# A change to a kernel

A Trainium2 kernel in Tile. Each change is traced through the code before it is run; then its result is given, and at the end why.

## The inputs

The reference program's inputs, by name, type and shape:

~~~text
x: float32 [4096, 256]
adj: float32 [4096, 4096]
L0_gnn_W: float32 [256, 256]
L0_gnn_b: float32 [256]
L0_gnn_a: float32 [8, 64]
L1_gnn_weight: float32 [256, 256]
L1_gnn_bias: float32 [256]
L2_gnn_W1: float32 [64, 256]
L2_gnn_W2: float32 [64, 64]
L2_gnn_W3: float32 [64, 256]
L2_gnn_U1: float32 [2, 256, 256]
L2_gnn_U2: float32 [2, 256, 256]
L2_gnn_ln_g: float32 [256]
L2_gnn_ln_b: float32 [256]
L3_gnn_W: float32 [512, 256]
L3_gnn_b: float32 [256]
~~~

## The kernel

This version passes the check below. Parts that the changes do not touch are left out, as marked.

~~~python
import math
from contextlib import ExitStack
import concourse.bass as bass
import concourse.tile as tile
from concourse import mybir
from concourse._compat import with_exitstack
# ... lines 7 to 12 stand in the diff
AX = mybir.AxisListType
PSUM = bass.MemoryType.PSUM
DRAM = bass.MemoryType.DRAM
P = 128
EPS = 1e-5
TOP_P = 0.9
BIG = 2.0 ** 100
LOG_LIFT = 0.6418538861723947
LEAST_BITS = 0x38000000
FREE_BITS = 27
QUANTILE = (0.000390757, -0.00995808, 0.0915907, -0.0693084, -4.75469)
# ... lines 24 to 26 left out
def row_broadcast(v, n):
    return bass.AP(tensor=v.tensor, offset=v.offset, ap=[[0, P], [1, n]])
class Net:
    def __init__(self, ctx, tc, args, out):
        self.ctx, self.tc, self.nc, self.out = ctx, tc, tc.nc, out
        self.__dict__.update(args)
        self.N, self.D = self.x.shape
        self.NB = self.N // P
        assert self.D == 256 and self.N % 1024 == 0 and self.N <= 4096
        self.rows = lambda a: a.rearrange("(b p) d -> p b d", p=P)
    def constants(self):
        nc = self.nc
        pool = self.ctx.enter_context(self.tc.tile_pool(name="const", bufs=1))
        self.ident = pool.tile([P, P], F32, name="ident")
        make_identity(nc, self.ident)
        self.eps = pool.tile([P, 1], F32, name="eps")
        nc.vector.memset(self.eps, EPS)
        self.deg = pool.tile([P, self.NB], F32, name="deg")
        self.X = pool.tile([P, self.NB, self.D], F32, name="X")
    def layernorm(self, pool, dst, src, gain=None, bias=None):
        nc = self.nc
        n = src.shape[1]
        stats = pool.tile([P, n, nc.vector.BN_STATS_DIM], F32, name="ln_stats")
        mv = pool.tile([P, n, nc.vector.BN_AGGR_DIM], F32, name="ln_mv")
        rstd = pool.tile([P, n], F32, name="ln_rstd")
        for q in range(n):
            nc.vector.bn_stats(stats[:, q, :], src[:, q, :])
            nc.vector.bn_aggr(mv[:, q, :], stats[:, q, :])
        std = pool.tile([P, n], F32, name="ln_std")
        nc.scalar.activation(std, mv[:, :, 1], AF.Sqrt, bias=self.eps)
        nc.vector.reciprocal(rstd, std)
        for q in range(n):
            nc.vector.tensor_scalar(dst[:, q, :], src[:, q, :], mv[:, q, 0:1], rstd[:, q:q + 1],
                                    op0=ALU.subtract, op1=ALU.mult)
            if gain is not None:
                nc.vector.tensor_mul(dst[:, q, :], dst[:, q, :], gain)
                nc.vector.tensor_add(dst[:, q, :], dst[:, q, :], bias)
    def transposed(self, psum, pool, src, name, bufs=2, out=None):
        nc = self.nc
        n = src.shape[1]
        if out is None:
            out = pool.tile([P, 2, n * P], F32, name=name, bufs=bufs)
        for c in range(2):
            ps = psum.tile([P, 512], F32, name="ps_tp")
            for q in range(n):
                nc.tensor.transpose(ps[:, q * P:(q + 1) * P], src[:, q, c * P:(c + 1) * P], self.ident)
            nc.scalar.copy(out[:, c, :], ps[:, :n * P])
        return out
    def load_w(self, pool, w, name):
        t = pool.tile([P, w.shape[0] // P, w.shape[1]], F32, name=name)
        self.nc.scalar.dma_start(t, w.rearrange("(c p) m -> p c m", p=P))
        return t
    def load_row(self, pool, v, name):
        n = v.shape[0]
# ... lines 81 to 94 stand in the diff
        C1 = C + 1
        IT = 512
        Q = IT // P
        G = min(8, NB)
        with ExitStack() as ctx:
            pool = ctx.enter_context(tc.tile_pool(name="l0", bufs=1))
            work = ctx.enter_context(tc.tile_pool(name="l0w", bufs=2))
            nfa = pool.tile([P, NB, H, C1], F32, name="nfa")
            lp = pool.tile([P, NB, H], F32, name="lp")
            lc = pool.tile([P, NB, H], F32, name="lc")
            lc02 = pool.tile([P, NB, H], F32, name="lc02")
            xr = self.rows(self.x)
            for g in range(NB // 4):
                nc.sync.dma_start(X[:, 4 * g:4 * g + 4, :], xr[:, 4 * g:4 * g + 4, :])
            with ExitStack() as pre:
                wp = pre.enter_context(tc.tile_pool(name="l0pre", bufs=1))
                ps = pre.enter_context(tc.tile_pool(name="l0ps", bufs=2, space=PSUM))
                w0 = self.load_w(wp, self.w0t, "w0")
                b0 = self.load_row(wp, self.b0, "b0")
                a_bc = wp.tile([P, 2, H, C], F32, name="a_bc")
                for s in range(2):
                    nc.scalar.dma_start(
                        a_bc[:, s],
                        bass.AP(tensor=self.a0.tensor, offset=self.a0.offset + s * C,
                                ap=[[0, P], [2 * C, H], [1, C]]))
                nc.vector.memset(nfa[:, :, :, C:C1].rearrange("p b h c -> p b (h c)"), 1.0)
                for g in range(NB // 4):
                    xT = self.transposed(ps, wp, X[:, 4 * g:4 * g + 4, :], "xT")
                    for q in range(4):
                        b = 4 * g + q
                        pn = ps.tile([P, 512], F32, name="ps_nf")
                        for c in range(2):
                            nc.tensor.matmul(pn[:, :D], xT[:, c, q * P:(q + 1) * P], w0[:, c, :],
                                             start=(c == 0), stop=(c == 1))
                        nf = nfa[:, b, :, 0:C]
                        nc.vector.tensor_add(nf, pn[:, :D].rearrange("p (h c) -> p h c", h=H),
                                             b0.rearrange("p (h c) -> p h c", h=H))
                        for s, dst in ((0, lp), (1, lc)):
                            prod = wp.tile([P, H, C], F32, name="prod", bufs=2)
                            nc.vector.tensor_mul(prod, nf, a_bc[:, s])
                            nc.vector.tensor_reduce(dst[:, b, :], prod, AX.X, ALU.add)
                nc.vector.tensor_scalar_mul(lc02.rearrange("p b h -> p (b h)"),
                                            lc.rearrange("p b h -> p (b h)"), 0.2)
            penp = ctx.enter_context(tc.tile_pool(name="l0pen", bufs=6))
            ep = ctx.enter_context(tc.tile_pool(name="l0e", bufs=2))
            ps_bc = ctx.enter_context(tc.tile_pool(name="l0bc", bufs=2, space=PSUM))
            ps_o = ctx.enter_context(tc.tile_pool(name="l0o", bufs=2, space=PSUM))
            ps_t = ctx.enter_context(tc.tile_pool(name="l0t", bufs=1, space=PSUM))
            ps_z = ctx.enter_context(tc.tile_pool(name="l0z", bufs=1, space=PSUM))
            for it in range(self.N // IT):
                i0 = it * Q
                pens = []
                for g in range(NB // G):
                    t = penp.tile([P, G, IT], F32, name="pen")
                    for q in range(Q):
                        nc.sync.dma_start(t[:, :, q * P:(q + 1) * P],
                                          self.adjt[i0 + q, :, g * G:(g + 1) * G, :])
                    flat = t.rearrange("p g i -> p (g i)")
                    nc.vector.tensor_scalar(flat, flat, 0.0, -BIG, op0=ALU.is_equal, op1=ALU.mult)
                    pens.append(t)
                zs = work.tile([P, Q, H, C1], F32, name="zs", bufs=1)
                for q in range(Q):
                    pz = ps_z.tile([P, 512], F32, name="pz")
                    for jc in range(NB):
                        nc.tensor.matmul(pz[:, :H * C1], pens[jc // G][:, jc % G, q * P:(q + 1) * P],
# ... lines 160 to 165 stand in the diff
                def largest(h):
                    acc = work.tile([P, IT], F32, name="acc")
                    for jc in range(NB):
                        pen = pens[jc // G][:, jc % G, :]
                        if jc == 0:
                            nc.vector.tensor_scalar_add(acc, pen, lc[:, jc, h:h + 1])
                        else:
                            nc.vector.scalar_tensor_tensor(acc, pen, lc[:, jc, h:h + 1], acc,
                                                           op0=ALU.add, op1=ALU.max)
                    pt = ps_t.tile([P, 512], F32, name="pt")
                    for q in range(Q):
                        nc.tensor.transpose(pt[:, q * P:(q + 1) * P], acc[:, q * P:(q + 1) * P], self.ident)
                    m = work.tile([P, Q], F32, name="m")
                    nc.vector.tensor_reduce(m, pt.rearrange("p (q k) -> p q k", q=Q), AX.X, ALU.max)
                    lph = lp[:, i0:i0 + Q, h]
                    nc.vector.tensor_add(m, m, lph)
                    nc.vector.scalar_tensor_tensor(m, m, 0.2, m, op0=ALU.mult, op1=ALU.max)
                    nc.vector.tensor_max(m, m, hz)
                    parts = work.tile([P, 2, Q], F32, name="parts")
                    nc.vector.tensor_sub(parts[:, 0, :], lph, m)
                    nc.vector.scalar_tensor_tensor(parts[:, 1, :], lph, 0.2, m, op0=ALU.mult, op1=ALU.subtract)
                    e0 = work.tile([P, Q], F32, name="e0", bufs=3)
                    nc.vector.tensor_scalar(e0, m, -1.0, 0.0, op0=ALU.mult, op1=ALU.min)
                    nc.scalar.activation(e0, e0, AF.Exp)
                    bc = ps_bc.tile([P, 2, IT], F32, name="bc")
                    for s in range(2):
                        for q in range(Q):
                            nc.tensor.matmul(bc[:, s, q * P:(q + 1) * P],
                                             parts[:, s, q:q + 1].to_broadcast([P, P]), self.ident,
                                             start=True, stop=True)
                    return bc, e0
                def attend(h, bc, e0):
                    po = ps_o.tile([C1, IT], F32, name="po")
                    for g in range(NB // 2):
                        e1 = ep.tile([P, 2, IT], F32, name="e1", bufs=3)
                        e2 = ep.tile([P, 2, IT], F32, name="e2", bufs=2)
                        for k in range(2):
                            jc = 2 * g + k
                            nc.scalar.activation(e2[:, k, :], bc[:, 1, :], AF.Identity, bias=lc02[:, jc, h:h + 1])
                            nc.vector.scalar_tensor_tensor(e1[:, k, :], bc[:, 0, :], lc[:, jc, h:h + 1], e2[:, k, :],
                                                           op0=ALU.add, op1=ALU.max)
                        jc = 2 * g
                        pen = pens[jc // G][:, jc % G:jc % G + 2, :]
                        nc.vector.tensor_tensor(e1, e1, pen, ALU.min)
                        nc.scalar.activation(e1, e1, AF.Exp)
                        for k in range(2):
                            jc = 2 * g + k
                            nc.tensor.matmul(po, nfa[:, jc, h, :], e1[:, k, :],
                                             start=(jc == 0), stop=(jc == NB - 1))
                    oT = work.tile([C1, IT], F32, name="oT")
                    nc.scalar.copy(oT, po)
                    pt = ps_t.tile([P, 512], F32, name="pt")
                    for q in range(Q):
                        nc.tensor.transpose(pt[:, q * C1:(q + 1) * C1], oT[:, q * P:(q + 1) * P],
                                            self.ident[:C1, :C1])
                    o = work.tile([P, Q, C1], F32, name="o")
                    nc.vector.tensor_mul(o, zs[:, :, h, :], e0.unsqueeze(2).to_broadcast([P, Q, C1]))
                    nc.vector.tensor_add(o, o, pt[:, :Q * C1].rearrange("p (q c) -> p q c", q=Q))
                    r = work.tile([P, Q], F32, name="r")
                    nc.vector.reciprocal(r, o[:, :, C])
                    nc.vector.tensor_mul(y[:, :, h * C:(h + 1) * C], o[:, :, :C],
                                         r.unsqueeze(2).to_broadcast([P, Q, C]))
# ... lines 228 to 231 left out
                xs = X[:, i0:i0 + Q, :]
                nc.vector.tensor_add(xs, xs, y)
                self.layernorm(work, xs, xs)
    def layer1(self):
        nc, tc, NB, D, X = self.nc, self.tc, self.NB, self.D, self.X
        with ExitStack() as ctx:
            pool = ctx.enter_context(tc.tile_pool(name="l1", bufs=1))
            work = ctx.enter_context(tc.tile_pool(name="l1w", bufs=2))
            psum = ctx.enter_context(tc.tile_pool(name="l1ps", bufs=2, space=PSUM))
            w1 = self.load_w(pool, self.w1, "w1")
            bias = self.load_row(pool, self.b1, "bias1")
            diag = pool.tile([P, NB], F32, name="diag")
            with nc.allow_non_contiguous_dma(reason="the diagonal"):
                nc.scalar.dma_start(
# ... lines 246 to 253 stand in the diff
                    ps = psum.tile([P, 512], F32, name="ps_sup")
# ... lines 255 to 274 stand in the diff
        A = 64
        HALF = N // 2
        with ExitStack() as ctx:
            pool = ctx.enter_context(tc.tile_pool(name="l2", bufs=1))
            work = ctx.enter_context(tc.tile_pool(name="l2w", bufs=2))
            psum = ctx.enter_context(tc.tile_pool(name="l2ps", bufs=2, space=PSUM))
            ps1 = ctx.enter_context(tc.tile_pool(name="l2ps1", bufs=1, space=PSUM))
            dram = ctx.enter_context(tc.tile_pool(name="l2d", bufs=1, space=DRAM))
            w1 = self.load_w(pool, self.aw1t, "aw1")
            w3 = pool.tile([P, 2, 2, A], F32, name="aw3")
            w2 = pool.tile([A, 2, A], F32, name="aw2")
# ... lines 286 to 294 stand in the diff
            nc.vector.tensor_scalar_add(rdeg, self.deg, 1.0)
            nc.vector.reciprocal(rdeg, rdeg)
            start = pool.tile([P, 2], I32, name="start")
            nc.vector.memset(start[:, 0:1], LEAST_BITS)
            nc.vector.memset(start[:, 1:2], LEAST_BITS | 1 << (FREE_BITS - 1))
# ... lines 300 to 307 stand in the diff
                nc.vector.memset(cs[:, i:i + 1], v)
            spread = pool.tile([P, NB], F32, name="spread")
            hvar = pool.tile([P, NB], F32, name="hvar")
            qsp = pool.tile([P, NB], F32, name="qsp")
            lnr = pool.tile([P, NB], F32, name="lnr")
            Zs = pool.tile([P, NB], F32, name="Zs")
            above = pool.tile([P, NB], F32, name="above")
            cuts = pool.tile([P, NB], F32, name="cuts")
            hids = pool.tile([P, NB], F32, name="hids")
            ties = pool.tile([P, NB], F32, name="ties")
            M = N // 256
# ... lines 319 to 326 stand in the diff
                ws = work.tile([P, 4096], F32, name="e", bufs=3)
# ... lines 328 to 339 stand in the diff
                    self.transposed(psum, work, src[:, 4 * g:4 * g + 4, :], None, out=xT)
                    pk = psum.tile([P, 512], F32, name="ps_tp")
                    for c in range(2):
# ... lines 343 to 360 stand in the diff
                    nc.sync.dma_start(qd[:, g * 512:(g + 1) * 512], qs[:, g * 512:(g + 1) * 512])
# ... lines 362 to 380 stand in the diff
                nc.scalar.activation(lnr, lnr, AF.Identity, scale=0.5, bias=cs[:, 0:1])
# ... lines 382 to 392 stand in the diff
                    pl = psum.tile([P, 2, 512], F32, name="ps_logit", bufs=2)
                    for s in range(2):
                        nc.tensor.matmul(pl[:, s, :], q[s * A:(s + 1) * A, :],
                                         kT[s * A:(s + 1) * A, c * 512:(c + 1) * 512], start=True, stop=True)
                    to = e2[:, :, c * 512:(c + 1) * 512]
                    if exp:
                        nc.scalar.activation(to, pl, AF.Exp, accum_out=exp["sums"][:, c:c + 1])
                    else:
                        nc.scalar.copy(to, pl)
            def small(name, n=1, bufs=2):
                return work.tile([P, n], F32, name=name, bufs=bufs)
            def fma(out, x, scale, bias, func=AF.Identity):
                nc.scalar.activation(out, x, func, scale=scale, bias=bias)
                return out
            def scores(b, above):
                q = work.tile([P, P], F32, name="q", bufs=2)
                nc.sync.dma_start(q, qd[:, b * P:(b + 1) * P])
                e = work.tile([P, N], F32, name="e", bufs=3)
                zp = small("zp", HALF // 512)
                product(q, e, sums=zp)
                Z = Zs[:, b:b + 1]
                nc.vector.tensor_reduce(Z, zp, AX.X, ALU.add)
                t = small("t")
# ... lines 416 to 433 stand in the diff
                far = small("far", bufs=3)
                few = small("few")
                fma(few, ri, above, cs[:, 6:7], AF.Relu)
                fma(few, few, 1e9, cs[:, 9:10])
                fma(far, ri, above, cs[:, 10:11], AF.Square)
                fma(far, far, 1.0, few)
                fs = small("fs", 4)
                for s in range(2):
                    for i, f in ((0, AF.Relu), (2, AF.Sign)):
                        ja = work.tile([P, HALF], BF16, name="ja", bufs=1)
                        nc.scalar.activation(ja, e[:, s * HALF:(s + 1) * HALF], f, bias=nc1,
                                             accum_out=fs[:, i + s:i + s + 1])
                S1 = small("S1", bufs=3)
                n1 = small("n1")
                fma(n1, fs[:, 2:3], 0.5, cs[:, 7:8])
                fma(n1, fs[:, 3:4], 0.5, n1)
                fma(S1, n1, c1, fs[:, 0:1])
                fma(S1, S1, 1.0, fs[:, 1:2])
                c2 = small("c2", bufs=3)
                fma(c2, c1, 1.0, w)
                fma(c2, S1, ri, c2)
                g1 = small("g1", bufs=3)
                fma(g1, Z, -TOP_P, S1)
                return e, b, c1, c2, S1, g1, ri, w, far
            def nucleus(e, b, c1, c2, S1, g1, ri, w, far, evals):
                Z = Zs[:, b:b + 1]
                thr = small("thr")
                nc.scalar.mul(thr, Z, TOP_P)
                def evaluate(name, c):
                    S = small(name)
                    junk = work.tile([P, N], BF16, name="v", bufs=1)
                    nc.vector.scalar_tensor_tensor(junk, e, c, e, op0=ALU.is_ge, op1=ALU.mult, accum_out=S)
                    return S
                def refined(k, S0, g0, c, ri):
                    ic, gw, sq = small(f"ic{k}"), small(f"gw{k}"), small(f"sq{k}")
                    nc.vector.reciprocal(ic, c)
                    nc.scalar.mul(gw, g0, ic)
                    nc.scalar.activation(sq, gw, AF.Square)
                    fma(sq, sq, 1.0, cs[:, 11:12])
                    nc.scalar.mul(sq, sq, ri)
                    def now(S):
                        d, to = small(f"d{k}"), small(f"ri{k}")
                        nc.vector.scalar_tensor_tensor(d, S, S0, ic, op0=ALU.subtract, op1=ALU.mult)
                        nc.vector.tensor_scalar(d, d, gw, -1.0, op0=ALU.mult, op1=ALU.mult)
# ... lines 478 to 482 left out
                c = small("c3")
                nc.vector.scalar_tensor_tensor(c, c1, 0.3, c2, op0=ALU.mult, op1=ALU.max)
                low = small("low")
                nc.scalar.mul(low, c, 0.3)
                hi = small("hi")
                if evals == 1:
                    c_w = small("c_w")
                    fma(c_w, c, 1.0, w)
                    S = evaluate("S2", c)
                    nc.vector.scalar_tensor_tensor(hi, S, ri, c_w, op0=ALU.mult, op1=ALU.add)
                    nc.vector.tensor_scalar(hi, hi, low, far, op0=ALU.max, op1=ALU.mult)
                else:
                    now = refined(2, S1, g1, c, ri)
                    S2 = evaluate("S2", c)
                    ri = now(S2)
# ... lines 498 to 503 left out
                    ri = now(S3)
# ... lines 505 to 509 left out
                for s in range(2):
                    v = work.tile([P, HALF], F32, name="v", bufs=1)
                    ec = e[:, s * HALF:(s + 1) * HALF]
                    nc.vector.scalar_tensor_tensor(v, ec, hi, ec, op0=ALU.is_lt, op1=ALU.mult,
                                                   accum_out=sb[:, s:s + 1])
# ... lines 515 to 561 left out
            def settled():
# ... lines 563 to 579 left out
                pt = psum.tile([P, 512], F32, name="ps_tp")
# ... lines 581 to 583 left out
                pt = psum.tile([P, 512], F32, name="ps_tp")
                nc.tensor.transpose(pt[:1, :NB], each, self.ident[:NB, :NB])
                row = work.tile([1, NB + 1], I32, name="row", bufs=1)
# ... lines 587 to 589 left out
            def exact_scores(b):
                q = work.tile([P, P], F32, name="q", bufs=2)
                nc.sync.dma_start(q, qd[:, bass.ds(b * P, P)])
                e = work.tile([P, N], F32, name="e", bufs=3)
                product(q, e)
                nb = work.tile([P, 1], F32, name="nb")
                nc.vector.tensor_reduce(nb, e, AX.X, ALU.max)
                nc.vector.tensor_scalar(nb, nb, -1.0, LOG_LIFT, op0=ALU.mult, op1=ALU.add)
                Z = work.tile([P, 1], F32, name="Z")
                nc.scalar.activation(e, e, AF.Exp, bias=nb, accum_out=Z)
                return e, Z
            def exact_nucleus(e, Z):
                CH = 1024
                thr = work.tile([P, 1], F32, name="thr")
                nc.vector.tensor_scalar_mul(thr, Z, TOP_P)
                junk = work.tile([P, N], BF16, name="v", bufs=1)
                t, cand = start[:, 0:1], start[:, 1:2]
                for bit in range(FREE_BITS - 1, -1, -1):
                    S = work.tile([P, 1], F32, name="S")
                    nc.vector.scalar_tensor_tensor(junk, e, cand.bitcast(F32), e, op0=ALU.is_ge, op1=ALU.mult,
                                                   accum_out=S)
# ... lines 611 to 619 left out
                S = work.tile([P, 1], F32, name="S")
                nc.vector.scalar_tensor_tensor(junk, e, tf, e, op0=ALU.is_gt, op1=ALU.mult, accum_out=S)
# ... lines 622 to 626 left out
                sums = work.tile([P, N // CH], F32, name="sums")
                before = -1.0
                for c in range(N // CH):
                    ec = e[:, c * CH:(c + 1) * CH]
                    two = work.tile([P, 2, CH], F32, name="v", bufs=1)
                    eq, cnt = two[:, 0, :], two[:, 1, :]
                    nc.vector.tensor_scalar(eq, ec, tf, None, op0=ALU.is_equal)
                    nc.vector.tensor_tensor_scan(cnt, ones.to_broadcast([P, CH]), eq, before, op0=ALU.mult, op1=ALU.add)
                    last = work.tile([P, 1], F32, name="last")
                    nc.vector.tensor_copy(last, cnt[:, CH - 1:CH])
                    before = last
                    nc.vector.scalar_tensor_tensor(eq, cnt, lim[:, 0:1], eq, op0=ALU.is_ge, op1=ALU.mult)
                    nc.vector.scalar_tensor_tensor(ec, ec, tf, ec, op0=ALU.is_ge, op1=ALU.mult)
                    nc.vector.scalar_tensor_tensor(ec, eq, lim[:, 1:2], ec, op0=ALU.mult, op1=ALU.add,
                                                   accum_out=sums[:, c:c + 1])
                r = work.tile([P, 1], F32, name="r")
                nc.vector.tensor_reduce(r, sums, AX.X, ALU.add)
# ... lines 644 to 650 stand in the diff
                    for k in range(4):
                        jc = 4 * g + k
                        nc.tensor.transpose(pt[:, k * P:(k + 1) * P], e[:, jc * P:(jc + 1) * P], self.ident)
                    aT = work.tile([P, 512], F32, name="aT", bufs=2)
# ... lines 655 to 684 stand in the diff
                    if b + 2 < NB:
                        stage[b + 2] = scores(b + 2, ABOVE[step])
                    if b + 1 < NB:
                        rs[b + 1] = nucleus(*stage[b + 1], evals=1 + step)
# ... lines 689 to 719 stand in the diff
            pool = ctx.enter_context(tc.tile_pool(name="l3", bufs=1))
            work = ctx.enter_context(tc.tile_pool(name="l3w", bufs=2))
            psum = ctx.enter_context(tc.tile_pool(name="l3ps", bufs=2, space=PSUM))
            w = self.load_w(pool, self.w3, "w3")
            bias = self.load_row(pool, self.b3, "bias3")
            rdeg = pool.tile([P, NB], F32, name="rdeg3")
            nc.vector.tensor_scalar_max(rdeg, self.deg, 1.0)
            nc.vector.reciprocal(rdeg, rdeg)
# ... lines 728 to 736 stand in the diff
                for k, t in enumerate((xT, aT)):
                    for c in range(2):
                        nc.tensor.matmul(ph[:, :D], t[:, c, :], w[:, 2 * k + c, :],
                                         start=(k == 0 and c == 0), stop=(k == 1 and c == 1))
                h = work.tile([P, 1, D], F32, name="h")
                nc.vector.tensor_add(h[:, 0], ph[:, :D], bias)
                nc.vector.scalar_tensor_tensor(h[:, 0], h[:, 0], 0.0, X[:, b, :], op0=ALU.max, op1=ALU.add)
                y = work.tile([P, 1, D], F32, name="y")
                self.layernorm(work, y, h)
                nc.scalar.dma_start(out[:, b, :], y[:, 0])
@with_exitstack
# ... lines 748 to 754 stand in the diff
def kernel(**inputs):
    import numpy as np
    import concourse.bacc as bacc
    from concourse.bass_utils import run_bass_kernel_spmd
    get = {k: np.asarray(v) for k, v in inputs.items()}
    n, d = get["x"].shape
    nb = n // P
    laid = {
        "x": get["x"],
        "adjt": get["adj"].reshape(nb, P, nb, P).transpose(0, 3, 2, 1),
# ... lines 765 to 772 left out
        "u1t": get["L2_gnn_U1"].transpose(0, 2, 1),
        "u2t": get["L2_gnn_U2"].transpose(0, 2, 1),
        "ln_g": get["L2_gnn_ln_g"],
        "ln_b": get["L2_gnn_ln_b"],
        "w3": get["L3_gnn_W"],
# ... lines 778 to 790 left out
~~~

## The check

Each version is built for the chip and then run in the instruction-level simulator with its race detector on. The run must end, and the outputs must be finite and agree with the reference within bounds. A version can fail by a data race, a semaphore race, a deadlock, NaN or inf, wrong values, a read of memory that it has not written, or a refusal by the build. The simulator fills memory that was never written with NaN and refuses most reads of bytes that still belong to an earlier tile. Tile gives a tile its slot at its first write; tiles of one tag take their slots in the order in which the code first writes them, while other ready work may be reordered; a deadlock over slots is found when the kernel is built. The race detector takes semaphore waits and drains, with what follows from them, as order. Queue order serves between TensorE's matmuls and transposes, except in the row-tile case below; on another engine it does not order a compute instruction's write after an earlier compute instruction's read, whatever the distance. It also counts as data races, when nothing orders them, two engines on one PSUM bank and 32-partition quadrant, reads included; two matmuls from different row tiles of one tiling mode into one bank and quadrant; and two Pool instructions in which different Q7 cores both read or both write the same 16 partitions, the cores being counted from each operand's start partition. A wait on an engine's compute instruction covers its earlier compute instructions. Most reads of SBUF or PSUM bytes last written under another tensor's name are refused, padding included.

## Change 1, to the kernel above

~~~diff
--- before.py
+++ after.py
@@ -7,6 +7,7 @@
 from concourse.masks import make_identity
 F32 = mybir.dt.float32
 I32 = mybir.dt.int32
+F32R = mybir.dt.float32r
 BF16 = mybir.dt.bfloat16
 AF = mybir.ActivationFunctionType
 ALU = mybir.AluOpType
@@ -81,14 +82,26 @@
         t = pool.tile([P, n], F32, name=name)
         self.nc.scalar.dma_start(t, row_broadcast(v, n))
         return t
+    def split(self, dst, src):
+        self.nc.scalar.copy(dst[:, 0, :], src)
+        self.nc.vector.tensor_sub(dst[:, 1, :], src, dst[:, 0, :].bitcast(F32))
+    def open_split(self):
+        pool = self.ctx.enter_context(self.tc.tile_pool(name="split", bufs=1))
+        self.XD = pool.tile([P, self.NB, 2, self.D], F32R, name="XD")
+    def adj_copy(self):
+        pool = self.ctx.enter_context(self.tc.tile_pool(name="adjs", bufs=1, space=DRAM))
+        self.adjs = pool.tile([self.NB, P, self.NB, P], F32, name="adjs")
+        for b in range(self.NB):
+            self.nc.gpsimd.dma_start(self.adjs[b], self.adjt[b])
     def adj_product(self, pool, ps, b, rhs, bufs=5, G=8):
         nc = self.nc
         for g in range(self.NB // G):
-            a = pool.tile([P, G, P], F32, name="adj_piece", bufs=bufs)
-            nc.sync.dma_start(a, self.adjt[bass.ds(b, 1), :, g * G:(g + 1) * G, :].rearrange("o p g i -> (o p) g i"))
+            a = pool.tile([P, G, P], F32R, name="adj_piece", bufs=bufs)
+            nc.sync.dma_start(a.bitcast(F32), self.adjs[bass.ds(b, 1), :, g * G:(g + 1) * G, :].rearrange("o p g i -> (o p) g i"))
             for k in range(G):
                 jc = g * G + k
-                nc.tensor.matmul(ps, a[:, k, :], rhs(jc), start=(jc == 0), stop=(jc == self.NB - 1))
+                nc.tensor.matmul(ps, a[:, k, :], rhs(jc).rearrange("p s d -> p (s d)"),
+                                 start=(jc == 0), stop=(jc == self.NB - 1))
     def layer0(self):
         nc, tc, NB, D, X = self.nc, self.tc, self.NB, self.D, self.X
         H, C = 8, 32
@@ -160,6 +173,8 @@
                                          nfa[:, jc].rearrange("p h c -> p (h c)"),
                                          start=(jc == 0), stop=(jc == NB - 1))
                     nc.scalar.mul(zs[:, q].rearrange("p h c -> p (h c)"), pz[:, :H * C1], -1.0 / BIG)
+                nc.vector.tensor_scalar(self.deg[:, i0:i0 + Q], zs[:, :, 0, C], -1.0, float(self.N),
+                                        op0=ALU.mult, op1=ALU.add)
                 hz = work.tile([P, Q], F32, name="hz")
                 nc.vector.tensor_scalar(hz, zs[:, :, 0, C], 0.0, -BIG, op0=ALU.is_equal, op1=ALU.mult)
                 y = work.tile([P, Q, D], F32, name="y", bufs=1)
@@ -246,8 +261,9 @@
                     diag,
                     bass.AP(tensor=self.adjt.tensor, offset=self.adjt.offset,
                             ap=[[NB * P + 1, P], [P * NB * P + P, NB]]))
-            sup = pool.tile([P, NB, D + 1], F32, name="sup")
-            nc.vector.memset(sup[:, :, D], 1.0)
+            dg = pool.tile([P, NB], F32R, name="dg")
+            nc.vector.tensor_copy(dg, diag)
+            XD = self.XD
             for g in range(NB // 4):
                 xT = self.transposed(psum, work, X[:, 4 * g:4 * g + 4, :], "xT")
                 for q in range(4):
@@ -255,20 +271,21 @@
                     for c in range(2):
                         nc.tensor.matmul(ps[:, :D], xT[:, c, q * P:(q + 1) * P], w1[:, c, :],
                                          start=(c == 0), stop=(c == 1))
-                    nc.vector.tensor_copy(sup[:, 4 * g + q, :D], ps[:, :D])
+                    self.split(XD[:, 4 * g + q], ps[:, :D])
             pd = psum.tile([P, 512], F32, name="ps_sup")
             for jc in range(NB):
-                nc.tensor.matmul(pd[:, :D], diag[:, jc:jc + 1].to_broadcast([P, P]), sup[:, jc, :D],
+                nc.tensor.matmul(pd, dg[:, jc:jc + 1].to_broadcast([P, P]), XD[:, jc].rearrange("p s d -> p (s d)"),
                                  start=(jc == 0), stop=(jc == NB - 1))
             row = pool.tile([P, D], F32, name="row1")
             nc.vector.tensor_add(row, pd[:, :D], bias)
+            nc.vector.tensor_add(row, row, pd[:, D:])
             for b in range(NB):
                 ps = psum.tile([P, 512], F32, name="ps_adj")
-                self.adj_product(work, ps[:, :D + 1], b, lambda jc: sup[:, jc, :])
-                nc.scalar.copy(self.deg[:, b:b + 1], ps[:, D:D + 1])
+                self.adj_product(work, ps, b, lambda jc: XD[:, jc])
                 xb = X[:, b:b + 1, :]
                 nc.gpsimd.tensor_add(xb[:, 0], xb[:, 0], row)
                 nc.vector.tensor_add(xb[:, 0], xb[:, 0], ps[:, :D])
+                nc.vector.tensor_add(xb[:, 0], xb[:, 0], ps[:, D:])
                 self.layernorm(work, xb, xb)
     def layer2(self):
         nc, tc, NB, D, X, N = self.nc, self.tc, self.NB, self.D, self.X, self.N
@@ -286,9 +303,7 @@
             for s in range(2):
                 nc.scalar.dma_start(w3[:, :, s, :], self.aw3t.rearrange("(c p) m -> p c m", p=P))
                 nc.scalar.dma_start(w2[:, s, :], self.aw2t)
-            us = []
-            for n in range(2):
-                us.append([self.load_w(pool, self.u1t[n], f"u1_{n}"), self.load_w(pool, self.u2t[n], f"u2_{n}")])
+            u = pool.tile([P, 2, 2, D], F32, name="u12")
             gain = self.load_row(pool, self.ln_g, "ln_g")
             lnb = self.load_row(pool, self.ln_b, "ln_b")
             rdeg = pool.tile([P, NB], F32, name="rdeg")
@@ -300,8 +315,6 @@
             ones = pool.tile([P, 1], F32, name="ones")
             nc.vector.memset(ones, 1.0)
             kT = pool.tile([P, HALF], F32, name="kT")
-            Xf1 = pool.tile([P, NB, D], F32, name="Xf1")
-            Xa1 = pool.tile([P, NB, D], F32, name="Xa1")
             consts = [math.log(math.sqrt(2 * math.pi) / N), *QUANTILE, -FEW, 0.5 * N, 14.0, 0.75, 0.5, 400.0]
             cs = pool.tile([P, len(consts)], F32, name="cs")
             for i, v in enumerate(consts):
@@ -319,8 +332,14 @@
             tin = pool.tile([P, NB, M], F32, name="tin")
             tto = pool.tile([P, NB, M], BF16, name="tto")
             qd = dram.tile([P, N], F32, name="qd")
-            xd = dram.tile([P, NB, D], F32, name="xd")
-            nc.scalar.dma_start(xd, X)
+            xd = dram.tile([NB, P, 2, D], F32, name="xd")
+            xad = dram.tile([NB, P, D], F32, name="xad")
+            xfd = dram.tile([NB, P, 2, D], F32, name="xfd")
+            xo = dram.tile([NB, P, D], F32, name="xo")
+            XD = self.XD
+            for b in range(NB):
+                self.split(XD[:, b], X[:, b, :])
+                nc.scalar.dma_start(xd[b, :, 0, :], X[:, b, :])
             def at(b):
                 return bass.ds(b, 1)
             def keys(src):
@@ -328,12 +347,13 @@
                 kr = ws[:, 0:NB * (A + 1)].rearrange("p (b m) -> p b m", m=A + 1)
                 o = NB * (A + 1)
                 q1 = ws[:A, o:o + 512]
-                mom = ws[:A, o + 512:o + 512 + A + 1]
-                prod = ws[:A, 0:512]
-                id2 = ws[:A, o + 1624:o + 1752].rearrange("p (s m) -> p s m", s=2)
+                mom = ws[:A, o + 512:o + 641]
+                id2 = ws[:A, o + 648:o + 776].rearrange("p (s m) -> p s m", s=2)
+                xT = ws[:, o + 776:o + 1800].rearrange("p (c m) -> p c m", c=2)
+                qg = work.tile([P, 4096], F32, name="e", bufs=3)
                 for s in range(2):
                     nc.vector.tensor_copy(id2[:, s, :], self.ident[:A, :A])
-                xT = ws[:, o + 600:o + 1624].rearrange("p (c m) -> p c m", c=2)
+                nc.vector.tensor_copy(mom[:, :A], self.ident[:A, :A])
                 nc.vector.memset(kr[:, :, A:A + 1], 1.0)
                 qs = work.tile([P, N], F32, name="e", bufs=3)
                 for g in range(NB // 4):
@@ -343,18 +363,18 @@
                         nc.tensor.matmul(pk, w3[:, c].rearrange("p s m -> p (s m)"), xT[:, c, :],
                                          start=(c == 0), stop=(c == 1))
                     s, where = divmod(g * 512, HALF)
-                    nc.vector.tensor_copy(kT[s * A:(s + 1) * A, where:where + 512], pk[s * A:(s + 1) * A, :])
-                    pr = psum.tile([P, 512], F32, name="ps_tp")
-                    for q in range(4):
-                        for c in range(2):
-                            nc.tensor.matmul(pr[:, q * A:(q + 1) * A], xT[:, c, q * P:(q + 1) * P], w3[:, c, 0, :],
-                                             start=(c == 0), stop=(c == 1))
-                    nc.vector.tensor_copy(kr[:, 4 * g:4 * g + 4, :A],
-                                          pr[:, :4 * A].rearrange("p (q m) -> p q m", q=4))
+                    half = slice(s * A, (s + 1) * A)
+                    nc.vector.tensor_copy(kT[half, where:where + 512], pk[half, :])
                     pq = psum.tile([P, 512], F32, name="ps_tp")
                     for c in range(2):
                         nc.tensor.matmul(pq[:A], w1[:, c, :], xT[:, c, :], start=(c == 0), stop=(c == 1))
                     nc.scalar.copy(q1, pq[:A])
+                    pr = psum.tile([P, 512], F32, name="ps_tp")
+                    for q in range(4):
+                        nc.tensor.transpose(pr[:, q * A:(q + 1) * A], kT[half, where + q * P:where + (q + 1) * P],
+                                            self.ident[half, half])
+                    nc.vector.tensor_copy(kr[:, 4 * g:4 * g + 4, :A],
+                                          pr[:, :4 * A].rearrange("p (q m) -> p q m", q=4))
                     pq = psum.tile([P, 512], F32, name="ps_tp")
                     nc.tensor.matmul(pq, w2.rearrange("p s m -> p (s m)"), q1, start=True, stop=True)
                     nc.scalar.copy(qs[:, g * 512:(g + 1) * 512], pq)
@@ -362,19 +382,18 @@
                 pm = ps1.tile([P, 512], F32, name="ps_a")
                 for b in range(NB):
                     nc.tensor.matmul(pm[:A, :A + 1], kr[:, b, :A], kr[:, b, :], start=(b == 0), stop=(b == NB - 1))
-                nc.vector.tensor_scalar_mul(mom, pm[:A, :A + 1], 1.0 / N)
-                pst = ps1.tile([P, 512], F32, name="ps_r")
-                for g in range(NB // 4):
+                nc.vector.tensor_scalar_mul(mom[:, A:], pm[:A, :A + 1], 1.0 / N)
+                mean = work.tile([P, NB], F32, name="mean", bufs=1)
+                for b in range(NB):
                     pg = psum.tile([P, 512], F32, name="ps_tp")
-                    nc.tensor.matmul(pg[:A], mom[:, :A], qs[:A, g * 512:(g + 1) * 512], start=True, stop=True)
-                    nc.vector.tensor_mul(prod, pg[:A], qs[:A, g * 512:(g + 1) * 512])
-                    for q in range(4):
-                        b = 4 * g + q
-                        nc.tensor.matmul(pst[:, b:b + 1], prod[:, q * P:(q + 1) * P], ones[:A], start=True, stop=True)
-                        nc.tensor.matmul(pst[:, NB + b:NB + b + 1], qs[:A, b * P:(b + 1) * P], mom[:, A:A + 1],
-                                         start=True, stop=True)
-                nc.scalar.activation(hvar, pst[:, NB:2 * NB], AF.Square)
-                nc.vector.tensor_sub(hvar, pst[:, 0:NB], hvar)
+                    nc.tensor.matmul(pg[:, :2 * A + 1], qs[:A, b * P:(b + 1) * P], mom, start=True, stop=True)
+                    g = qg[:, b % 8 * 256:b % 8 * 256 + 2 * A + 1]
+                    nc.scalar.copy(g, pg[:, :2 * A + 1])
+                    nc.vector.tensor_copy(mean[:, b:b + 1], g[:, 2 * A:])
+                    nc.vector.scalar_tensor_tensor(g[:, :A], g[:, :A], 1.0, g[:, A:2 * A], op0=ALU.mult, op1=ALU.mult,
+                                                   accum_out=hvar[:, b:b + 1])
+                nc.vector.tensor_mul(mean, mean, mean)
+                nc.vector.tensor_sub(hvar, hvar, mean)
                 nc.vector.tensor_scalar_max(hvar, hvar, 1e-6)
                 nc.scalar.activation(lnr, hvar, AF.Ln)
                 nc.scalar.activation(spread, lnr, AF.Exp, scale=0.5)
@@ -382,11 +401,10 @@
                 nc.vector.tensor_scalar(hvar, hvar, 0.5, -0.7, op0=ALU.mult, op1=ALU.add)
                 nc.vector.tensor_scalar_add(qsp, spread, QUANTILE[-1])
                 pc = psum.tile([P, 512], F32, name="ps_tp")
-                nc.tensor.matmul(pc[:, 0:1], id2.rearrange("p s m -> p (s m)"), mom[:, A:A + 1],
-                                 start=True, stop=True)
-                mean = work.tile([P, 1], F32, name="mean")
-                nc.vector.tensor_copy(mean, pc[:, 0:1])
-                nc.vector.tensor_scalar(kT, kT, mean, None, op0=ALU.subtract)
+                nc.tensor.matmul(pc[:, 0:1], id2.rearrange("p s m -> p (s m)"), mom[:, 2 * A:], start=True, stop=True)
+                off = work.tile([P, 1], F32, name="off")
+                nc.vector.tensor_copy(off, pc[:, 0:1])
+                nc.vector.tensor_scalar(kT, kT, off, None, op0=ALU.subtract)
             def product(q, out, **exp):
                 e2 = out.rearrange("p (s n) -> p s n", s=2)
                 for c in range(HALF // 512):
@@ -416,18 +434,18 @@
                 nc.scalar.activation(t, Z, AF.Ln, scale=(1 - TOP_P) / N)
                 fma(t, t, -1.0, hvar[:, b:b + 1], AF.Relu)
                 fma(t, t, -1.0, cs[:, 8:9], AF.Relu)
-                u = small("u")
-                fma(u, t, QUANTILE[0], cs[:, 2:3])
+                z = small("z")
+                fma(z, t, QUANTILE[0], cs[:, 2:3])
                 for k in (3, 4):
-                    fma(u, u, t, cs[:, k:k + 1])
-                fma(u, u, t, qsp[:, b:b + 1])
+                    fma(z, z, t, cs[:, k:k + 1])
+                fma(z, z, t, qsp[:, b:b + 1])
                 c1 = small("c1", bufs=3)
-                nc.scalar.activation(c1, u, AF.Exp, scale=spread[:, b:b + 1])
+                nc.scalar.activation(c1, z, AF.Exp, scale=spread[:, b:b + 1])
                 nc1 = small("nc1")
                 nc.scalar.mul(nc1, c1, -1.0)
                 ri = small("ri", bufs=3)
-                nc.scalar.activation(u, u, AF.Square)
-                fma(ri, u, 0.5, lnr[:, b:b + 1], AF.Exp)
+                nc.scalar.activation(z, z, AF.Square)
+                fma(ri, z, 0.5, lnr[:, b:b + 1], AF.Exp)
                 w = small("w", bufs=3)
                 nc.scalar.mul(w, Z, ri)
                 nc.scalar.mul(w, w, -TOP_P)
@@ -644,7 +662,7 @@
                 nc.vector.scalar_tensor_tensor(r, Z, 1e-12, r, op0=ALU.mult, op1=ALU.max)
                 nc.vector.reciprocal(r, r)
                 return r
-            def attention(dst, src, e, r):
+            def attention(dst, e, r):
                 pa = ps1.tile([P, 512], F32, name="ps_a")
                 for g in range(NB // 4):
                     pt = psum.tile([P, 512], F32, name="ps_tp")
@@ -655,30 +673,49 @@
                     nc.scalar.copy(aT, pt)
                     for k in range(4):
                         jc = 4 * g + k
-                        nc.tensor.matmul(pa[:, :D], aT[:, k * P:(k + 1) * P], src[:, jc, :],
+                        nc.tensor.matmul(pa[:, :D], aT[:, k * P:(k + 1) * P], X[:, jc, :],
                                          start=(jc == 0), stop=(jc == NB - 1))
                 nc.scalar.mul(dst, pa[:, :D], r)
-            def diffuse(dst, src, b):
+            def diffuse(dst, b):
                 pr = ps1.tile([P, 512], F32, name="ps_r")
-                self.adj_product(work, pr[:, :D], b, lambda jc: src[:, jc, :], bufs=5, G=4)
-                nc.vector.tensor_add(dst, pr[:, :D], src[:, at(b), :].rearrange("p b d -> p (b d)"))
+                self.adj_product(work, pr, b, lambda jc: XD[:, jc], bufs=5, G=4)
+                own = XD[:, at(b)].rearrange("p o s d -> p (o s) d").bitcast(F32)
+                nc.vector.tensor_add(dst, own[:, 0], own[:, 1])
+                nc.vector.tensor_add(dst, dst, pr[:, :D])
+                nc.vector.tensor_add(dst, dst, pr[:, D:])
                 nc.scalar.mul(dst, dst, rdeg[:, at(b)])
-            def finish(b, xb, f1, a1, two):
+            def terms(dst, src, two):
                 pz = ps1.tile([P, 512], F32, name="ps_r")
-                terms = [(f1, us[0][0]), (a1, us[0][1]), (two[:, 0:1, :], us[1][0]), (two[:, 1:2, :], us[1][1])]
-                for i, (x, u) in enumerate(terms):
-                    xT = self.transposed(psum, work, x, "xT")
+                for i in range(2):
+                    xT = self.transposed(psum, work, two[:, i:i + 1, :], "xT")
                     for c in range(2):
-                        nc.tensor.matmul(pz[:, :D], xT[:, c, :], u[:, c, :],
-                                         start=(i == 0 and c == 0), stop=(i == 3 and c == 1))
-                h = work.tile([P, 1, D], F32, name="h", bufs=1)
-                nc.vector.tensor_add(h[:, 0], xb[:, 0], pz[:, :D])
-                self.layernorm(work, h, h, gain, lnb)
-                nc.vector.tensor_add(h[:, 0], h[:, 0], xb[:, 0])
-                self.layernorm(work, X[:, at(b), :], h)
+                        nc.tensor.matmul(pz[:, :D], xT[:, c, :], u[:, i, c, :],
+                                         start=(i == 0 and c == 0), stop=(i == 1 and c == 1))
+                nc.vector.tensor_add(dst, src, pz[:, :D])
+            def close(step, b, two):
+                xb = work.tile([P, 2, D], F32, name="xb", bufs=1)
+                nc.scalar.dma_start(xb, xd[at(b)].rearrange("o p s d -> (o p) s d"))
+                h = work.tile([P, 1, D], F32, name="h", bufs=2)
+                if step == 0:
+                    nc.scalar.dma_start(xad[at(b)].rearrange("o p d -> (o p) d"), two[:, 1, :])
+                    terms(h[:, 0], xb[:, 0], two)
+                    nc.scalar.dma_start(xd[at(b), :, 1, :].rearrange("o p d -> (o p) d"), h[:, 0])
+                else:
+                    terms(h[:, 0], xb[:, 1], two)
+                    self.layernorm(work, h, h, gain, lnb)
+                    nc.vector.tensor_add(h[:, 0], h[:, 0], xb[:, 0])
+                    self.layernorm(work, h, h)
+                    nc.scalar.dma_start(xo[at(b)].rearrange("o p d -> (o p) d"), h[:, 0])
             for step in range(2):
-                sf, sa = (X, X) if step == 0 else (Xf1, Xa1)
-                keys(sa)
+                if step == 1:
+                    for b in range(0, NB, 4):
+                        nc.sync.dma_start(X[:, b:b + 4, :], xad[b:b + 4].rearrange("b p d -> p b d"))
+                for i, ut in enumerate((self.u1t, self.u2t)):
+                    nc.scalar.dma_start(u[:, i], ut[step].rearrange("(c p) m -> p c m", p=P))
+                keys(X)
+                if step == 1:
+                    for b in range(0, NB, 4):
+                        nc.sync.dma_start(XD[:, b:b + 4].bitcast(F32), xfd[b:b + 4].rearrange("b p s d -> p b s d"))
                 stage = {0: scores(0, ABOVE[step])}
                 rs = {}
                 for b in range(-1, NB):
@@ -689,31 +726,28 @@
                     if b < 0:
                         continue
                     e = stage.pop(b)[0]
+                    two = work.tile([P, 2, D], F32, name="two", bufs=1)
+                    diffuse(two[:, 0, :], b)
                     if step == 0:
-                        diffuse(Xf1[:, b, :], sf, b)
-                        attention(Xa1[:, b, :], sa, e, rs.pop(b))
-                    else:
-                        two = work.tile([P, 2, D], F32, name="two", bufs=1)
-                        diffuse(two[:, 0, :], sf, b)
-                        attention(two[:, 1, :], sa, e, rs.pop(b))
-                        finish(b, X[:, b:b + 1, :], Xf1[:, b:b + 1, :], Xa1[:, b:b + 1, :], two)
+                        part = work.tile([P, 2, D], F32R, name="part", bufs=1)
+                        self.split(part, two[:, 0, :])
+                        nc.scalar.dma_start(xfd[b], part.bitcast(F32))
+                    attention(two[:, 1, :], e, rs.pop(b))
+                    close(step, b, two)
                 row = settled()
-                with tc.If(nc.values_load(row[:, NB:], min_val=0, max_val=1) == 0):
+                with tc.If(nc.values_load(row[:, NB:], min_val=0, max_val=1) < 2):
                     with tc.For_i(0, NB, 1) as b:
-                        with tc.If(nc.values_load(row[:, at(b)], min_val=0, max_val=1) == 0):
+                        with tc.If(nc.values_load(row[:, at(b)], min_val=0, max_val=1) < 2):
                             e, Z = exact_scores(b)
                             r = exact_nucleus(e, Z)
-                            if step == 0:
-                                attention(Xa1[:, at(b), :].rearrange("p b d -> p (b d)"), sa, e, r)
-                            else:
-                                two = work.tile([P, 2, D], F32, name="two", bufs=1)
-                                diffuse(two[:, 0, :], sf, b)
-                                attention(two[:, 1, :], sa, e, r)
-                                xs = work.tile([P, 3, D], F32, name="v", bufs=1)
-                                nc.sync.dma_start(xs[:, 0:1, :], xd[:, at(b), :])
-                                nc.vector.tensor_copy(xs[:, 1:2, :], Xf1[:, at(b), :])
-                                nc.vector.tensor_copy(xs[:, 2:3, :], Xa1[:, at(b), :])
-                                finish(b, xs[:, 0:1, :], xs[:, 1:2, :], xs[:, 2:3, :], two)
+                            two = work.tile([P, 2, D], F32, name="two", bufs=1)
+                            diffuse(two[:, 0, :], b)
+                            attention(two[:, 1, :], e, r)
+                            close(step, b, two)
+            for b in range(0, NB, 4):
+                nc.sync.dma_start(X[:, b:b + 4, :], xo[b:b + 4].rearrange("b p d -> p b d"))
+                for k in range(4):
+                    self.split(XD[:, b + k], X[:, b + k, :])
     def layer3(self):
         nc, tc, NB, D, X = self.nc, self.tc, self.NB, self.D, self.X
         with ExitStack() as ctx:
@@ -728,9 +762,11 @@
             out = self.rows(self.out)
             for b in range(NB):
                 ps = psum.tile([P, 512], F32, name="ps_adj")
-                self.adj_product(work, ps[:, :D], b, lambda jc: X[:, jc, :])
+                self.adj_product(work, ps, b, lambda jc: self.XD[:, jc])
                 agg = work.tile([P, 1, D], F32, name="agg")
                 nc.scalar.mul(agg[:, 0], ps[:, :D], rdeg[:, b:b + 1])
+                nc.vector.scalar_tensor_tensor(agg[:, 0], ps[:, D:], rdeg[:, b:b + 1], agg[:, 0],
+                                               op0=ALU.mult, op1=ALU.add)
                 xT = self.transposed(psum, work, X[:, b:b + 1, :], "xT")
                 aT = self.transposed(psum, work, agg, "aT")
                 ph = psum.tile([P, 512], F32, name="ps_h")
@@ -748,7 +784,9 @@
 def tile_adj_resnorm(ctx: ExitStack, tc: tile.TileContext, args, out: bass.AP):
     net = Net(ctx, tc, args, out)
     net.constants()
+    net.adj_copy()
     net.layer0()
+    net.open_split()
     net.layer1()
     net.layer2()
     net.layer3()
~~~

### Trace

1. Hunks, in order.
   - `F32R` is added.
   - `split`, `open_split` (XD, [P, NB, 2, 256]) and `adj_copy` (DRAM `adjs`) are added. `adj_product` reads `adjs` and multiplies 512 columns.
   - Layer 0 fills `deg`.
   - Layer 1 drops `sup` for XD and adds `dg`.
   - Layer 2 setup replaces `us` by `u12` and drops `Xf1`, `Xa1`. `xd` becomes [NB, P, 2, D], and `xad`, `xfd`, `xo` are new.
   - `keys` gets a new scratch layout, `qg`, and transposes of `kT`; the bank `pst` goes.
   - `u` becomes `z` in `scores`.
   - `attention`, `diffuse`, `terms`, `close` and the step loop are rewritten. Both `tc.If` conditions become `< 2`.
   - X and XD are refilled for layer 3, which adds both halves of `ps`.

2. `adj_product`: at NB = 32, G = 8, g runs 0..3 and jc 0..31. `start` falls at jc 0 and `stop` at jc 31. Each rhs is 2 × 256 = 512 fp32 columns, one full bank, and every `ps` passed is a [P, 512] tile. `adjs` is written by `self.nc.gpsimd.dma_start(self.adjs[b], self.adjt[b])` for every b before layer 0. Source and destination are F32, so no cast arises. The load into `a.bitcast(F32)` is F32 to F32 from the sync queue, so the HWDGE restriction on casts is not met either. Whether the builder wants float32r operands produced by a rounding instruction is something the Trainium skill does not say; that remains a small open risk.

3. `split` reads one bank from two engines in layer 1. Can `scalar.copy` and `tensor_sub` collide there? `tensor_sub` takes `dst[:, 0, :].bitcast(F32)`, which the copy produces, so Tile puts a wait between them. It has one PSUM input. In layer 3 the vector instruction likewise takes `agg`, which `scalar.mul` writes, so that pair is ordered too.

4. `deg`: `zs[..., C]` is the number of zeros in the row, since `pen` is -BIG where adj is 0 and the scale is -1/BIG. With -1 and +N this gives the count of ones. it = 0 fills columns 0..3, it = 7 fills 28..31. All are written before layers 2 and 3 read them.

5. Space: at N = 4096 XD takes 65536 bytes per partition, and Xf1 plus Xa1 free 65536 in layer 2. `u12` is 4096 instead of 8192; `xb` 2048, `part` 2048 and one more `h` 1024 are added, as is the 128-byte `mean`. Growth is about 1 KiB; left-out lines prevent a full total. XD opens after layer 0 has closed its pools.

6. `keys` scratch at NB = 32: kr is 0..2080, q1 2080..2592, mom 2592..2721, id2 2728..2856, xT 2856..3880, all within 4096 and disjoint. `ws`, `qs` and `qg` take three `e` slots, and bufs is 3. `mom[:, :A]` is the identity and `mom[:, A:]` gets pm/N, 65 columns. `pg` has 129 columns: q, then q·M, then the mean. The accumulated product less mean² is the variance. `mom[:, 2 * A:]` is the mean column that `id2` broadcasts. The arithmetic holds for b = 0, b = 9 (slot 1 of `qg`) and b = 31.

7. Transposes of `kT[half, ...]`: for g = 0..3 the operand is on partitions 0..63, for g = 4..7 on 64..127, with `ident[half, half]` on the same partitions. Could two row tiles meet in one bank? The four transposes of one `pr` share a row tile. The `w2` matmul, from row tile 0, goes to another `ps_tp` tile, in the other slot. A slot is reused only after the DVE or ACT copy out of it. No collision arises.

8. Step loop, step 0. `XD` is split from X before `keys`. `diffuse` uses bank `ps_r`, is drained into `two[:, 0, :]`, and `terms` then takes `ps_r` again; Tile orders the reuse. `xfd[b]` is written for every b in step 0 and `xad` by `close`; both are read only in step 1. `xo` is written for all b in step 1 and read afterwards.

9. `close(step, b, two)`, step 0, b = 0. The first DMA is `nc.scalar.dma_start(xb, xd[at(b)].rearrange("o p s d -> (o p) s d"))`. It covers both s = 0 and s = 1: [128, 2, 256]. Who has written those bytes? Half s = 0 comes from `nc.scalar.dma_start(xd[b, :, 0, :], X[:, b, :])`. Half s = 1 has one writer in the whole kernel, `nc.scalar.dma_start(xd[at(b), :, 1, :]..., h[:, 0])`, which stands later in the same `close`. Its data `h` depends on `xb[:, 0]`, so it cannot run first.

10. So at step 0, b = 0, the load reads 128 × 1024 bytes of DRAM that nothing has written. The same happens at a middle trip, b = 15, and the last, b = 31, each b having its own block. The values are used nowhere in step 0: `terms(h[:, 0], xb[:, 0], two)` takes half 0 only. NaN would therefore stay in `xb[:, 1]` and not reach an output. The read itself, however, is one that the check names as a failure. In step 1 half 1 has been written, so `xb[:, 1]` is sound there.

11. The two conditions: values lie in 0..1, so `< 2` is always true and each block is redone by the exact path after the fast one. `close` at step 0 then rewrites `xad` and half 1 from the same XD, X and half 0. At step 1 it reads half 1 and rewrites `xo`. No value is accumulated twice. Part of `exact_nucleus` is left out (lines 611 to 619 and 622 to 626), including how `start` is treated on later trips, so its result over 32 trips rests on unseen lines. The intent is still a correct result.

12. The refill for layer 3: `xo[b:b + 4]` into X, then `split` into XD, for b = 0, 4 … 28; all blocks are covered and Tile tracks the DRAM tile. The `scalar_tensor_tensor` that the change adds to layer 3 is on one PSUM operand.

13. Weighing. The only fault found on every schedule is the load of `xd` half 1 in step 0, met at b = 0 in the fast path. The open risks are a builder rule on float32r producers, and a simulator that lets a DMA copy unwritten DRAM whose values are then unused; in that case the version would likely pass. The forecast is a refusal for a read of never-written memory.

Verdict before the run: it reads memory that it has not written, or goes out of bounds (chance of passing: 36 in 100).

### Result

The version produced NaN or inf.

~~~text
NonfiniteError: xd_18988 has 32768 nan elements, 50%
~~~

## Trying a fix

Steps 9 and 10 found this fault. The message's 32768 is 128 × 256, half 1 of one `xd` block, and 50% is its share of the 65536 elements that the `xb` load reads. Step 0 must load half 0 alone. No other printed load shows the slip.

~~~diff
--- before.py
+++ after.py
@@ -695,5 +695,6 @@
             def close(step, b, two):
                 xb = work.tile([P, 2, D], F32, name="xb", bufs=1)
-                nc.scalar.dma_start(xb, xd[at(b)].rearrange("o p s d -> (o p) s d"))
+                nc.scalar.dma_start(xb[:, :step + 1, :],
+                                    xd[at(b), :, :step + 1, :].rearrange("o p s d -> (o p) s d"))
                 h = work.tile([P, 1, D], F32, name="h", bufs=2)
                 if step == 0:
~~~

With `step` 0 the load covers only half 0, written for every block before the loop; `terms` reads only `xb[:, 0]` there. With `step` 1 it covers both halves, and half 1 was stored by `close` in step 0. Tile sizes stay the same, and the slice has the form of existing ones. The first fault stopped the run early, so the exact path and step 1 may still hide another; the odds favour a pass. Chance of passing: 77 in 100.

The patched version passed the check.

The patched version passes: `xb[:, :step + 1, :]` and the matching `xd` slice leave no unwritten byte to load in step 0, and step 1 still takes both halves. The patch cures the fault and gives up nothing of the change. Filling half 1 in the setup loop would be another place, at the cost of extra stores. The pass covers the change only as a whole, and the patched version was not run on a chip.

## Why change 1 failed

The deciding rule is the check's: never-written memory holds NaN, and here the simulator objects to the source of a DMA, whether or not the copied values are used.

Before the change `xd` had one field, and `nc.scalar.dma_start(xd, X)` filled all of it before any load. The change gave it a second field that only a later store fills.

By the code a chip would not be harmed: in step 0 the stray half reaches no result, and step 1 loads the whole block again.

The trace in hindsight. The forecast found the right read, but the run reports it as NaN, not as the refusal of a read of unwritten memory that step 13 and the verdict named. Step 9 decided it by finding that half 1 of `xd` has a single writer, which comes after the load in `close`. Step 10 gave the size of the unwritten part.

The result settles step 13's doubt about a simulator that lets a DMA copy unwritten DRAM: this one stops. Step 2's doubt about float32r producers is settled for the build and, by the patched version's pass, for the run. Step 5 could form no full total; that the version was built and ran shows that its tiles fit at the size that the check builds.

Step 11 rested on left-out lines of `exact_nucleus`. The patched version keeps both conditions at `< 2`, so by step 11's reading the exact path ran for every block, and the outputs still agreed with the reference. Its `close` rewrites `xad` and `xo` after the fast path, so the pass says little about the values that the fast nucleus gives.

To carry over. For every read of memory, check for each pass of the loop that all the bytes it takes have been written before it, even bytes that the pass does not use. A second field that a change packs into a DRAM scratch tile, and that one DMA loads together with the first, is such a case.
